# Re-plan of the PSUM banks for output projection and weight transposes, with a new interleave of the row-max pass on TensorE and VectorE

A Trainium2 kernel in raw Bass, reviewed for correctness before it was run.

## The reference

~~~python
import numpy as np
import jax
import jax.numpy as jnp
def _softmax(x, axis=-1):
    return jax.nn.softmax(x, axis=axis)
def _gelu(x):
    return jax.nn.gelu(x, approximate=True)
def _silu(x):
    return jax.nn.silu(x)
def _sigmoid(x):
    return jax.nn.sigmoid(x)
def _layernorm(x, axis=-1, eps=1e-05):
    m = jnp.mean(x, axis=axis, keepdims=True)
    v = jnp.var(x, axis=axis, keepdims=True)
    return (x - m) / jnp.sqrt(v + eps)
def _scatter_add(tgt, idx, src, axis=0):
    return tgt.at[idx].add(src)
def _segment_sum(src, seg, n):
    return jax.ops.segment_sum(src, seg, n)
kernel_name = 'mk_seq_preln_d1_jaxref_r8_1aa4ef'
def setup_inputs(seed: int=0):
    np.random.seed(seed)
    _w = jnp.asarray
    def _L0_attn_setup():
        import jax, jax.numpy as jnp
        import numpy as np
        B, S, D = (2, 256, 256)
        N_HEADS, N_KV_HEADS = (16, 4)
        HEAD_DIM = D // N_HEADS
        def _apply_rope(xh, positions):
            Dh = xh.shape[-1]
            half = Dh // 2
            freqs = 1.0 / 10000.0 ** (jnp.arange(half, dtype=jnp.float32) / half)
            angles = positions[:, None].astype(jnp.float32) * freqs[None, :]
            cos, sin = (jnp.cos(angles), jnp.sin(angles))
            xp = xh.reshape(*xh.shape[:-1], half, 2)
            x0, x1 = (xp[..., 0], xp[..., 1])
            r0 = x0 * cos - x1 * sin
            r1 = x0 * sin + x1 * cos
            return jnp.stack([r0, r1], axis=-1).reshape(xh.shape)
        key = jax.random.key(seed)
        ks = jax.random.split(key, 5)
        x = jax.random.normal(ks[0], (B, S, D), dtype=jnp.float32)
        W_q = jax.random.normal(ks[1], (D, D), dtype=jnp.float32) * 0.02
        W_k = jax.random.normal(ks[2], (D, N_KV_HEADS * HEAD_DIM), dtype=jnp.float32) * 0.02
        W_v = jax.random.normal(ks[3], (D, N_KV_HEADS * HEAD_DIM), dtype=jnp.float32) * 0.02
        W_o = jax.random.normal(ks[4], (D, D), dtype=jnp.float32) * 0.02
        return {'x': x, 'W_q': W_q, 'W_k': W_k, 'W_v': W_v, 'W_o': W_o}
    _L0_attn_in = _L0_attn_setup()
    def _L0_ffn_setup():
        import jax, jax.numpy as jnp
        import numpy as np
        D_MODEL = 256
        HIDDEN = int(2 * D_MODEL * 4 / 3)
        def ternary_quant(w):
            s = jnp.mean(jnp.abs(w))
            q = jnp.clip(jnp.round(w / s), -1.0, 1.0) * s
            return w + jax.lax.stop_gradient(q - w)
        key = jax.random.key(seed)
        k0, k1, k2, k3 = jax.random.split(key, 4)
        x = jax.random.normal(k0, (4, 512, D_MODEL), dtype=jnp.float32)
        std_in = 1.0 / np.sqrt(D_MODEL)
        std_h = 1.0 / np.sqrt(HIDDEN)
        w1 = jax.random.uniform(k1, (HIDDEN, D_MODEL), jnp.float32, -std_in, std_in)
        w3 = jax.random.uniform(k2, (HIDDEN, D_MODEL), jnp.float32, -std_in, std_in)
        w2 = jax.random.uniform(k3, (D_MODEL, HIDDEN), jnp.float32, -std_h, std_h)
        return {'x': x, 'w1': w1, 'w3': w3, 'w2': w2}
    _L0_ffn_in = _L0_ffn_setup()
    _d = {'L0_attn_x': _L0_attn_in['x'], 'L0_attn_W_q': _L0_attn_in['W_q'], 'L0_attn_W_k': _L0_attn_in['W_k'], 'L0_attn_W_v': _L0_attn_in['W_v'], 'L0_attn_W_o': _L0_attn_in['W_o'], 'L0_ffn_w1': _L0_ffn_in['w1'], 'L0_ffn_w3': _L0_ffn_in['w3'], 'L0_ffn_w2': _L0_ffn_in['w2']}
    _x0 = _d['L0_attn_x']
    _d['L0_attn_x'] = jax.random.normal(jax.random.fold_in(jax.random.key(seed), 1), (4, 256, 256), dtype=_x0.dtype)
    del _x0
    return _d
def reference(L0_attn_x, L0_attn_W_q, L0_attn_W_k, L0_attn_W_v, L0_attn_W_o, L0_ffn_w1, L0_ffn_w3, L0_ffn_w2):
    def _L0_attn_ref(x, W_q, W_k, W_v, W_o):
        import jax, jax.numpy as jnp
        import numpy as np
        B, S, D = (2, 256, 256)
        N_HEADS, N_KV_HEADS = (16, 4)
        HEAD_DIM = D // N_HEADS
        def _apply_rope(xh, positions):
            Dh = xh.shape[-1]
            half = Dh // 2
            freqs = 1.0 / 10000.0 ** (jnp.arange(half, dtype=jnp.float32) / half)
            angles = positions[:, None].astype(jnp.float32) * freqs[None, :]
            cos, sin = (jnp.cos(angles), jnp.sin(angles))
            xp = xh.reshape(*xh.shape[:-1], half, 2)
            x0, x1 = (xp[..., 0], xp[..., 1])
            r0 = x0 * cos - x1 * sin
            r1 = x0 * sin + x1 * cos
            return jnp.stack([r0, r1], axis=-1).reshape(xh.shape)
        b, s, d = x.shape
        positions = jnp.arange(s)
        rep = N_HEADS // N_KV_HEADS
        Q = (x @ W_q).reshape(b, s, N_HEADS, HEAD_DIM).transpose(0, 2, 1, 3)
        K = (x @ W_k).reshape(b, s, N_KV_HEADS, HEAD_DIM).transpose(0, 2, 1, 3)
        V = (x @ W_v).reshape(b, s, N_KV_HEADS, HEAD_DIM).transpose(0, 2, 1, 3)
        Qr = _apply_rope(Q, positions)
        K_rep = jnp.tile(K, (1, rep, 1, 1))
        V_rep = jnp.tile(V, (1, rep, 1, 1))
        Kr = _apply_rope(K_rep, positions)
        scores = jnp.einsum('bhqd,bhkd->bhqk', Qr, Kr) / HEAD_DIM ** 0.5
        weights = jax.nn.softmax(scores, axis=-1)
        out = jnp.einsum('bhqk,bhkd->bhqd', weights, V_rep)
        out = out.transpose(0, 2, 1, 3).reshape(b, s, d)
        return out @ W_o
    def _L0_ffn_ref(x, w1, w3, w2):
        import jax, jax.numpy as jnp
        import numpy as np
        D_MODEL = 256
        HIDDEN = int(2 * D_MODEL * 4 / 3)
        def ternary_quant(w):
            s = jnp.mean(jnp.abs(w))
            q = jnp.clip(jnp.round(w / s), -1.0, 1.0) * s
            return w + jax.lax.stop_gradient(q - w)
        w1q = ternary_quant(w1)
        w3q = ternary_quant(w3)
        w2q = ternary_quant(w2)
        h1 = jnp.einsum('bsd,hd->bsh', x, w1q)
        h3 = jnp.einsum('bsd,hd->bsh', x, w3q)
        g = jax.nn.silu(h1) * h3
        return jnp.einsum('bsh,dh->bsd', g, w2q)
    x = L0_attn_x
    x = x + _L0_attn_ref(_layernorm(x, axis=-1), L0_attn_W_q, L0_attn_W_k, L0_attn_W_v, L0_attn_W_o)
    x = x + _L0_ffn_ref(_layernorm(x, axis=-1), L0_ffn_w1, L0_ffn_w3, L0_ffn_w2)
    return x
_drawn_inputs = setup_inputs
def setup_inputs(seed=0):
    import zlib
    import numpy as np
    out = dict(_drawn_inputs(seed))
    spreads = {}
    factors = {'L0_attn_W_q': 8.0,
     'L0_attn_W_k': 8.0,
     'L0_attn_W_v': 8.0,
     'L0_attn_W_o': 8.0,
     'L0_ffn_w1': 6.838,
     'L0_ffn_w3': 6.662,
     'L0_ffn_w2': 6.673}
    for name, (base, spread) in spreads.items():
        noise = np.random.default_rng([zlib.crc32(name.encode()), seed]).standard_normal(out[name].shape)
        drawn = base * np.exp(spread * noise) if base else spread * noise
        out[name] = jnp.asarray(drawn.astype(out[name].dtype))
    for name, factor in factors.items():
        out[name] = (out[name] * factor).astype(out[name].dtype)
    return out
~~~

## The kernel before

This version passed the check below.

Parts that the change does not touch are left out, as marked.

~~~python
from contextlib import ExitStack
import numpy as np
import concourse.bass as bass
from concourse import mybir
F32 = mybir.dt.float32
BF16 = mybir.dt.bfloat16
F16 = mybir.dt.float16
ALU = mybir.AluOpType
ACT = mybir.ActivationFunctionType
AX = mybir.AxisListType
P = 128
NB, S, D = 4, 256, 256
NT = NB * S // P
HD, NKV, REP = 16, 4, 4
NH = NKV * REP
NQK = NH + NKV
QKV = D + 2 * NKV * HD
KC = D // P
HID = int(2 * D * 4 / 3)
CH = 6
HC = 114
HP = CH * HC
LAST = HID - (CH - 1) * HC
SLOT = 6 * HD
MROW = 3
EPS = 1e-5
UPS = (1, 2, 1, 2, 1, 2, 1, 2)
NU = NB * CH
WIDE = 16
W3SHIFT = 2.0 ** -6
WARM = 40
VW = 32
def build(nc, x, wqkv, wo, w1, w3, w2, consts, out):
    ctx = ExitStack()
    with ctx:
        def sb(name, shape, dt=F32):
            return ctx.enter_context(nc.sbuf_tensor(name, shape, dt))
        def sem(name):
            return ctx.enter_context(nc.semaphore(name))
# ... lines 40 to 47 left out
        idb = sb("idb", [P, P], BF16)
        idh = sb("idh", [P, P], F16)
        ones = sb("ones", [P, P])
        mhalf = sb("mhalf", [P, 2])
# ... lines 52 to 99 left out
        ps = ctx.enter_context(nc.psum_tensor("ps", [P, 8, 512], F32))
        def bank(i, n=512):
            return ps[:, i, 0:n]
        in_x = [sem(f"in_x{b}") for b in range(NB)]
        in_cst, in_wqkv, in_wo = sem("in_cst"), sem("in_wqkv"), sem("in_wo")
# ... lines 105 to 108 left out
        hT_psum, hT_ready, qkv_psum = sem("hT_psum"), sem("hT_ready"), sem("qkv_psum")
        rope_prod, v_ready, roped = sem("rope_prod"), sem("v_ready"), sem("roped")
        p0k_ready, p1k_ready = sem("p0k_ready"), sem("p1k_ready")
        p0_ready, r1_ready, p1_ready = sem("p0_ready"), sem("r1_ready"), sem("p1_ready")
        q_parts, k_parts = sem("q_parts"), sem("k_parts")
        stack_psum, stack_act, stack_dve = sem("stack_psum"), sem("stack_act"), sem("stack_dve")
        max_psum, max_done, nms_ready = sem("max_psum"), sem("max_done"), sem("nms_ready")
        nmT_psum, nmT_ready, mrows = sem("nmT_psum"), sem("nmT_ready"), sem("mrows")
        score_psum, exp_done, pv_done = sem("score_psum"), sem("exp_done"), sem("pv_done")
        ot_ready, o_psum, on_ready = sem("ot_ready"), sem("o_psum"), sem("on_ready")
        oT_psum, oT_ready, wo_psum, x1_ready = sem("oT_psum"), sem("oT_ready"), sem("wo_psum"), sem("x1_ready")
        var2, rstd2, h2_ready, h2T_psum = sem("var2"), sem("rstd2"), sem("h2_ready"), sem("h2T_psum")
        h2hi, h2lo = sem("h2hi"), sem("h2lo")
        wsum_ready, wtot_psum, scale_ready, tern_ready = sem("wsum_ready"), sem("wtot_psum"), sem("scale_ready"), sem("tern_ready")
        wT_psum, wT_act, wT_dve = sem("wT_psum"), sem("wT_act"), sem("wT_dve")
        up_psum, tanh_done, g_ready, ghi, glo = sem("up_psum"), sem("tanh_done"), sem("g_ready"), sem("ghi"), sem("glo")
        down_psum, y_ready, stored = sem("down_psum"), sem("y_ready"), sem("stored")
        def qkv_bank(t):
            return 6 if t in (0, 2, 4) else 7
        def proj_bank(b, qt):
            return bank((6, 3)[qt] if b == NB - 1 else 4 + qt, D)
        def up_bank(n):
            return 4 + n % 2 if n < WIDE else (4, 5, 6, 3)[n % 4]
        def down_bank(t):
            return bank((7, 2, 7)[t // 2])[:, (t % 2) * D:(t % 2 + 1) * D] if t < NT - 2 else bank((2, 1)[t % 2], D)
        def h2_bank(b, qt):
            return bank(qt if b == NB - 1 else 7, D).rearrange("p (k n) -> p k n", k=KC)
        def first_unit(v):
            return sum(UPS[:v])
        block = ctx.enter_context(nc.Block())
        @block.sync
        def _(sp):
            def load_x(b):
                sp.dma_start(x_sb[:, 2 * b:2 * b + 2, :],
                             x[b].rearrange("(t p) d -> p t d", p=P)).then_inc(in_x[b], 16)
            load_x(0)
            sp.dma_start(cst[:, :], consts).then_inc(in_cst, 16)
            for i, w in enumerate(wqkv):
                n0 = (0, D, D + NKV * HD)[i]
# ... lines 148 to 153 left out
            for i, (w, wn) in enumerate(((w1, w1n), (w3, w3n))):
                sp.dma_start(wn[:, 0:CH - 1, :],
                             w[0:(CH - 1) * HC, :].rearrange("(c p) d -> p c d", p=HC)).then_inc(in_w[i], 16)
                sp.dma_start(wn[0:LAST, CH - 1, :], w[(CH - 1) * HC:HID, :]).then_inc(in_w[i], 16)
            sp.dma_start(w2n[:, :, 0:HID], w2.rearrange("(k p) h -> p k h", p=P)).then_inc(in_w[2], 16)
            def max_rows(b):
                sp.wait_ge(nmT_ready, b + 1)
                for m in range(MROW):
                    sp.dma_start(qs[SLOT + m:SLOT + m + 1, b % 2, :, :],
# ... lines 163 to 259 left out
        def _(act):
            act.wait_ge(in_cst, 16)
            nc.scalar.activation(idb[:, :], id32, ACT.Copy).then_inc(idents, 1)
            nc.scalar.activation(idh[:, :], id32, ACT.Copy).then_inc(idents, 1)
            def evac_hT(t):
                act.wait_ge(hT_psum, t + 1)
                nc.scalar.activation(hT[:, t % 2].rearrange("p k n -> p (k n)"), bank(2 + t % 2, D), ACT.Copy).then_inc(hT_ready, 1)
            def evac_v(t):
                act.wait_ge(qkv_psum, t + 1)
# ... lines 269 to 271 left out
                nc.scalar.activation(vst[:, t, :, 0:HD],
                                     bank(qkv_bank(t))[:, NQK * HD:QKV].rearrange("p (k d) -> p k d", d=HD),
                                     ACT.Copy).then_inc(v_ready, 1)
            def split0(t):
                act.wait_ge(roped, t + 1)
                src = rq[:, t % 4, 0:NH * HD].rearrange("p (h d) -> p h d", d=HD).unsqueeze(2)
                nc.scalar.activation(part[:, t % 4, 0:NH, 0:3, :], src.broadcast_to([P, NH, 3, HD]),
                                     ACT.Copy).then_inc(p0_ready, 1)
            def split1(t):
                act.wait_ge(r1_ready, t + 1)
                src = r1[:, t % 4, 0:NH * HD].rearrange("p (h d) -> p h d", d=HD).unsqueeze(2)
                nc.scalar.activation(part[:, t % 4, 0:NH, 3:5, :], src.broadcast_to([P, NH, 2, HD]),
                                     ACT.Copy).then_inc(p1_ready, 1)
            def evac_q(b, i):
                act.wait_ge(stack_psum, 5 * b + (1, 2, 4, 5)[i])
                half, qt = i % 2, i // 2
                nc.scalar.activation(qs[0:SLOT, b % 2, 8 * half:8 * half + 8, qt * P:(qt + 1) * P],
                                     ps[0:SLOT, i, :].bitcast(BF16).rearrange("p (h n) -> p h n", n=P),
                                     ACT.Copy).then_inc(stack_act, 1)
            def evac_oT(b, qt):
                act.wait_ge(oT_psum, 2 * b + qt + 1)
                nc.scalar.activation(oT[:, qt].rearrange("p k n -> p (k n)"), proj_bank(b, qt), ACT.Copy).then_inc(oT_ready, 1)
            def evac_ot(b, half):
                act.wait_ge(pv_done, 8 * b + 4 * half + 4)
                if b >= 1 and half == 0:
                    act.wait_ge(o_psum, 2 * b)
                nc.scalar.activation(ot[:, 2 * half:2 * half + 2, :].rearrange("p k s -> p (k s)"),
                                     bank(6), ACT.Copy).then_inc(ot_ready, 1)
            def exps(b, v):
                n = 8 * b + v
                act.wait_ge(score_psum, n + 1)
                if n >= 3:
                    act.wait_ge(pv_done, n - 2)
                src = ps[:, 2 * (n % 2):2 * (n % 2) + 2, :].rearrange("p a s -> p (a s)")
                nc.scalar.activation(pt[:, n % 3].rearrange("p r s -> p (r s)"), src, ACT.Exp,
                                     scale=float(HD) ** -0.5).then_inc(exp_done, 1)
            def split_h2(b, qt):
                t = 2 * b + qt
                act.wait_ge(h2T_psum, t + 1)
                nc.scalar.activation(h2T[:, 0, :, t * P:(t + 1) * P],
                                     h2_bank(b, qt), ACT.Copy).then_inc(h2hi, 1)
            def weight_sum(i):
                for wn in ((w1n, w3n, w2n)[i],):
                    n = HC if i < 2 else P
                    act.wait_ge(in_w[i], 32 if i < 2 else 16)
                    if i == 0:
                        act.wait_ge(dve_pad, 4)
                    else:
                        act.wait_ge(wsum_ready, i)
                    src = wn[:, :, :].rearrange("p c d -> p (c d)")
                    m = src.shape[1]
                    nc.scalar.activation(wabs[0:n, 0:m], src, ACT.Abs,
                                         accum_out=wsum[0:n, i:i + 1]).then_inc(wsum_ready, 1)
            def evac_wT(w):
                for k in range(KC):
                    act.wait_ge(wT_psum, 2 * w + k + 1)
                    nc.scalar.activation((w1T, w3T)[w][:, k, :], bank(6 + k).bitcast(F16)[:, 0:HP], ACT.Copy,
                                         scale=1.0 if w == 0 else W3SHIFT).then_inc(wT_act, 1)
            def tanh(n):
                act.wait_ge(up_psum, n + 1)
                if n == 0:
                    act.wait_ge(scale_ready, 4)
                if n >= 4:
                    act.wait_ge(g_ready, n - 3)
                nc.scalar.activation(u[:, n % 4, :], ps[0:HC, up_bank(n), 0:S], ACT.Tanh,
                                     scale=sgate[0:HC, :]).then_inc(tanh_done, 1)
            def gate_hi(n):
                act.wait_ge(g_ready, n + 1)
                nc.scalar.activation(gT[:, 0, n, :], g[:, n % 4, :], ACT.Copy).then_inc(ghi, 1)
            evac_hT(0)
            evac_hT(1)
# ... lines 343 to 361 left out
            evac_q(1, 0)
            weight_sum(1)
            evac_q(1, 2)
            weight_sum(2)
            for b in range(NB):
                t = 2 * b + 4
                if 1 <= b and t < NT:
                    evac_hT(t)
                    evac_hT(t + 1)
                if b >= 1:
                    evac_oT(b - 1, 0)
                    evac_oT(b - 1, 1)
                if b >= 2:
                    evac_wT(b - 2)
                for v in range(8):
                    if b < NB - 1:
                        exps(b, v)
                    else:
                        for n in range(first_unit(v), first_unit(v + 1)):
                            tanh(n)
                            if n == first_unit(v):
                                exps(b, v)
                            if n >= 1:
# ... lines 385 to 398 left out
                    if v == 4:
                        evac_ot(b, 0)
                    if b >= 1 and v == (3 if b == NB - 1 else 4):
                        split_h2(b - 1, 0)
                    if b >= 1 and v == (5 if b == NB - 1 else 6):
                        split_h2(b - 1, 1)
                evac_ot(b, 1)
# ... lines 406 to 425 left out
        def _(dve):
            nc.vector.memset(w1n[96:HC, CH - 1, :], 0.0).then_inc(dve_pad, 1)
            nc.vector.memset(w3n[96:HC, CH - 1, :], 0.0).then_inc(dve_pad, 1)
            nc.vector.memset(w2n[:, :, HID:HP], 0.0).then_inc(dve_pad, 1)
            nc.vector.memset(wsum[:, :], 0.0).then_inc(dve_pad, 1)
            steps = [0]
# ... lines 432 to 480 left out
            def evac_q(b, i):
                dve.wait_ge(stack_psum, 5 * b + (1, 2, 4, 5)[i])
                half, qt = i % 2, i // 2
                nc.vector.tensor_copy(qs[0:SLOT, b % 2, 8 * half:8 * half + 8, qt * P:(qt + 1) * P],
                                      ps[0:SLOT, i, :].bitcast(BF16).rearrange("p (h n) -> p h n", n=P)
                                      ).then_inc(stack_dve, 1)
            def evac_k(b):
                dve.wait_ge(stack_psum, 5 * b + 3)
                nc.vector.tensor_copy(ks[0:SLOT, b % 2, :, :].rearrange("p k s -> p (k s)"),
                                      ps[0:SLOT, 7, :].bitcast(BF16)).then_inc(stack_dve, 1)
            def row_max(b, w):
                qt, kv, rp = w // 8, (w // 2) % 4, w % 2
                dve.wait_ge(max_psum, 16 * b + w + 1)
                if w == 0 and b >= 1:
                    dve.wait_ge(nms_ready, b)
                nc.vector.tensor_reduce(nmx[:, qt, 2 * rp * NKV + kv:(2 * rp + 1) * NKV + kv + 1:NKV],
                                        bank(4 + w % 2).rearrange("p (r s) -> p r s", r=2),
                                        axis=AX.X, op=ALU.max, negate=True).then_inc(max_done, 1)
            def split_max(b):
                dve.wait_ge(max_done, 16 * b + 16)
                if b >= 1:
                    dve.wait_ge(nmT_psum, b)
# ... lines 503 to 505 left out
                nc.vector.tensor_tensor(nms[:, :, 2, :], nmr[:, :, :], nms[:, :, 1, :],
                                        ALU.subtract).then_inc(nms_ready, 1)
            def evac_max(b):
                dve.wait_ge(nmT_psum, b + 1)
                if b >= 2:
                    dve.wait_ge(mrows, 16 * MROW * (b - 1))
                nc.vector.tensor_copy(nmT[:, b % 2, :], ps[0:MROW * NH, 5, 0:S // 2].bitcast(BF16)).then_inc(nmT_ready, 1)
            def normalise(b, qt):
                dve.wait_ge(o_psum, 2 * b + qt + 1)
# ... lines 515 to 522 left out
            def residual(b, qt):
                t = 2 * b + qt
                dve.wait_ge(wo_psum, t + 1)
                nc.vector.tensor_tensor(x1[:, t, :], x_sb[:, t, :], proj_bank(b, qt), ALU.add).then_inc(x1_ready, 1)
            def norm2(b):
                dve.wait_ge(rstd2, b + 1)
# ... lines 529 to 534 left out
            def split_h2(b, qt):
# ... lines 536 to 538 left out
                nc.vector.tensor_tensor(h2T[:, 1, :, sl], h2_bank(b, qt),
                                        h2T[:, 0, :, sl], ALU.subtract).then_inc(h2lo, 1)
            def layer_norm2_stats(b):
                dve.wait_ge(x1_ready, 2 * b + 2)
                stats(x1, st2, mv2, b, var2)
            def scales():
                dve.wait_ge(wtot_psum, 1)
                nc.vector.tensor_scalar(scl[:, :], bank(4, 3), 1.0 / (HID * D), None, ALU.mult).then_inc(scale_ready, 1)
                dve.wait_ge(scale_ready, 1)
                nc.vector.tensor_scalar(thr[:, :], scl[:, :], 0.5, None, ALU.mult).then_inc(scale_ready, 1)
                nc.vector.tensor_scalar(nthr[:, :], scl[:, :], -0.5, None, ALU.mult).then_inc(scale_ready, 1)
                nc.vector.tensor_scalar(sgate[:, :], scl[:, 0:1], -0.5, None, ALU.mult).then_inc(scale_ready, 1)
                chain(nc.vector.tensor_tensor(sout[:, 0:1], scl[:, 0:1], scl[:, 1:2], ALU.mult))
                chain(nc.vector.scalar_tensor_tensor(sout[:, 1:2], sout[:, 0:1], -0.5 / W3SHIFT, scl[:, 2:3],
                                                     ALU.mult, ALU.mult))
            def evac_w2T():
                for k in range(KC):
                    dve.wait_ge(wT_psum, 4 + k + 1)
                    nc.vector.tensor_copy(w2T[:, :, k * P:(k + 1) * P],
                                          ps[0:HC, 2 + k, :].bitcast(F16)[:, 0:CH * P].rearrange("p (c n) -> p c n", c=CH)
                                          ).then_inc(wT_dve, 1)
            def gate(n):
                yb = ps[0:HC, up_bank(n), :]
                dve.wait_ge(tanh_done, n + 1)
                if n >= 4:
                    dve.wait_ge(glo, n - 3)
                chain(nc.vector.scalar_tensor_tensor(uv[:, n % 4, :], u[:, n % 4, :], 1.0, yb[:, 0:S],
                                                     ALU.add, ALU.mult))
                nc.vector.tensor_tensor(g[:, n % 4, :], uv[:, n % 4, :], yb[:, S:2 * S], ALU.mult).then_inc(g_ready, 1)
            def output(n):
                dve.wait_ge(down_psum, n + 1)
                t = 2 * n if n < NB - 1 else NB - 1 + n
                e = t + 2 if n < NB - 1 else t + 1
                src = ps[:, (7, 2, 7, 2, 1)[n], 0:(e - t) * D].rearrange("p (t d) -> p t d", d=D)
                nc.vector.scalar_tensor_tensor(y[:, t:e, :], src, sout[:, 1:2], x1[:, t:e, :],
                                               ALU.mult, ALU.add).then_inc(y_ready, 1)
# ... lines 575 to 591 left out
            for w in range(16):
                row_max(0, w)
                if w == 1:
                    rope(3)
# ... lines 596 to 604 left out
                if w == 15:
                    evac_q(1, 3)
            split_max(0)
            evac_max(0)
            for b in range(NB):
                t = 2 * b + 4
                if b >= 1:
                    normalise(b - 1, 0)
                    normalise(b - 1, 1)
                if b == 0:
                    rope(t)
                if b == 0:
                    scales()
                if b == NB - 1:
                    evac_w2T()
                if b >= 1:
                    residual(b - 1, 0)
                    residual(b - 1, 1)
                for v in range(8):
                    if b + 1 < NB:
                        row_max(b + 1, 2 * v)
                        row_max(b + 1, 2 * v + 1)
                    if v == 0 and b == 0:
                        rope(5)
                    if v in (0, 2) and b == 1:
                        rope(6 + v // 2)
                    if b >= 1 and v == 0:
                        layer_norm2_stats(b - 1)
                    if b >= 1 and v == (2 if b < NB - 1 else 1):
                        norm2(b - 1)
                    if b == 0 and v == 1:
                        norm1(3)
                    if b == NB - 1:
                        for n in range(first_unit(v), first_unit(v + 1)):
                            gate(n)
                    if b >= 1 and v == (3 if b == NB - 1 else 5):
                        split_h2(b - 1, 0)
                    if b >= 1 and v == (5 if b == NB - 1 else 7):
                        split_h2(b - 1, 1)
                if b + 1 < NB:
                    split_max(b + 1)
                if b + 2 < NB:
                    evac_q(b + 2, 1)
                    evac_k(b + 2)
                    evac_q(b + 2, 3)
                if b + 1 < NB:
                    evac_max(b + 1)
            b, n = NB - 1, 2 * CH
            normalise(b, 0)
            normalise(b, 1)
            output(0)
            gate(n)
            gate(n + 1)
            residual(b, 0)
            residual(b, 1)
            layer_norm2_stats(b)
# ... lines 661 to 673 left out
        def _(pe):
            def tr_h(t):
# ... lines 676 to 680 left out
                for k in range(KC):
                    last = nc.tensor.transpose(bank(2 + t % 2)[:, k * P:(k + 1) * P], hn[:, t, k * P:(k + 1) * P], id32)
                last.then_inc(hT_psum, 1)
            def project(t):
                pe.wait_ge(hT_ready, t + 1)
                if t == 0:
                    pe.wait_ge(in_wqkv, 48)
                if t >= 2:
                    pe.wait_ge(v_ready, t - 1 if t < 6 else t)
                if t in (3, 5, 6):
                    pe.wait_ge(stack_dve, 3 * (t // 2 - 1) + 2)
                for k in range(KC):
                    last = nc.tensor.matmul(bank(qkv_bank(t), QKV), hT[:, t % 2, k, :], wqkv_sb[:, k, :],
                                            start=(k == 0), stop=(k == KC - 1))
                last.then_inc(qkv_psum, 1)
            def stack_q(b, i):
                half, qt = i % 2, i // 2
                t = 2 * b + qt
                pe.wait_ge(q_parts, t + 1)
                if t == 0:
                    pe.wait_ge(idents, 1)
                dst = ps[0:SLOT, i, :].bitcast(BF16)
                for j in range(8):
                    last = nc.tensor.transpose(dst[:, j * P:(j + 1) * P],
                                               part[:, t % 4, 8 * half + j].rearrange("p s d -> p (s d)"), idb[:, :])
                last.then_inc(stack_psum, 1)
            def stack_k(b):
                pe.wait_ge(k_parts, 2 * b + 2)
                if b == 0:
                    pe.wait_ge(idents, 1)
                dst = ps[0:SLOT, 7, :].bitcast(BF16)
                for kv in range(NKV):
                    for kt in range(2):
# ... lines 714 to 716 left out
                last.then_inc(stack_psum, 1)
            def max_scores(b, w):
                qt, kv, rp = w // 8, (w // 2) % 4, w % 2
                n = 16 * b + w
                if w % 8 == 0:
                    pe.wait_ge(stack_act, 2 * b + 1 + w // 8)
                    pe.wait_ge(stack_dve, 3 * b + 2 + w // 8)
                if w == 0 and b >= 1:
                    pe.wait_ge(nmT_ready, b)
                if w == 0 and b >= 2:
                    pe.wait_ge(x1_ready, 2 * (b - 1))
                if n == 16:
                    pe.wait_ge(scale_ready, 1)
                if n >= 2:
                    pe.wait_ge(max_done, n - 1)
                for r in range(2):
                    last = nc.tensor.matmul(bank(4 + w % 2)[:, r * S:(r + 1) * S],
                                            qs[0:SLOT, b % 2, (2 * rp + r) * NKV + kv, qt * P:(qt + 1) * P],
                                            ks[0:SLOT, b % 2, kv, :], start=True, stop=True)
                last.then_inc(max_psum, 1)
            def scores(b, v):
                n, kv, kt = 8 * b + v, v // 2, v % 2
                if v == 0:
                    pe.wait_ge(mrows, 16 * MROW * (b + 1))
                    pe.wait_ge(pool_init, 5)
                if v == 0:
                    pe.wait_ge(stack_act, 2 * min(b + 2, NB))
                    pe.wait_ge(stack_dve, 3 * min(b + 2, NB))
                    pe.wait_ge(hT_ready, min(2 * b + 6, NT))
                    if b >= 1:
                        pe.wait_ge(on_ready, 2 * b)
                if b == NB - 1 and v == 1:
                    pe.wait_ge(wT_dve, 2)
                if n >= 2:
                    pe.wait_ge(exp_done, n - 1)
                for h in range(2):
                    last = nc.tensor.matmul(bank(2 * (n % 2) + h), ks[0:SLOT + MROW, b % 2, kv, kt * P:(kt + 1) * P],
                                            qs[0:SLOT + MROW, b % 2, 2 * h * NKV + kv:(2 * h + 1) * NKV + kv + 1:NKV, :],
                                            start=True, stop=True)
                last.then_inc(score_psum, 1)
            def pv(b, v):
                n, kv, kt = 8 * b + v, v // 2, v % 2
                pe.wait_ge(exp_done, n + 1)
                if v == 0:
                    pe.wait_ge(v_ready, max(2 * b + 2, 5))
                    if b >= 1:
                        pe.wait_ge(ot_ready, 2 * b)
                    if b >= 2:
                        pe.wait_ge(wT_act, 2 * (b - 1))
                if v == 4:
                    pe.wait_ge(ot_ready, 2 * b + 1)
                for r in range(REP):
                    last = nc.tensor.matmul(ps[VW * r:VW * (r + 1), 6, (kv % 2) * S:(kv % 2 + 1) * S],
                                            vst[:, 2 * b + kt, kv, :], pt[:, n % 3, r, :],
                                            start=(kt == 0), stop=(kt == 1))
                last.then_inc(pv_done, 1)
            def tr_max(b):
                pe.wait_ge(nms_ready, b + 1)
                dst = ps[0:MROW * NH, 5, 0:S // 2].bitcast(BF16)
                for qt in range(2):
                    last = nc.tensor.transpose(dst[:, qt * P:(qt + 1) * P], nms[:, qt].rearrange("p m h -> p (m h)"), idb[:, :])
                last.then_inc(nmT_psum, 1)
            def tr_o(b, qt):
                if qt == 0:
                    pe.wait_ge(ot_ready, 2 * b + 2)
                    pe.wait_ge(stack_act, 2 * min(b + 3, NB))
                    pe.wait_ge(stack_dve, 3 * min(b + 3, NB))
                for kv in range(NKV):
                    last = nc.tensor.transpose(bank(qt)[:, kv * P:(kv + 1) * P], ot[:, kv, qt * P:(qt + 1) * P], id32)
                last.then_inc(o_psum, 1)
            def tr_on(b, qt):
                pe.wait_ge(on_ready, 2 * b + qt + 1)
                if b + 1 < NB:
                    pe.wait_ge(max_done, 16 * (b + 2))
                    pe.wait_ge(nmT_ready, b + 2)
                o = on[:, qt].rearrange("p r k d -> p (r k d)")
                for k in range(KC):
                    last = nc.tensor.transpose(proj_bank(b, qt)[:, k * P:(k + 1) * P], o[:, k * P:(k + 1) * P], id32)
                last.then_inc(oT_psum, 1)
            def out_proj(b, qt):
                pe.wait_ge(oT_ready, 2 * b + qt + 1)
                if b == 0 and qt == 0:
                    pe.wait_ge(in_wo, 16)
                for k in range(KC):
# ... lines 801 to 803 left out
            def tr_h2(b, qt):
# ... lines 805 to 807 left out
                last.then_inc(h2T_psum, 1)
            def tr_w(w, k, bk):
                pe.wait_ge(tern_ready, w + 1)
                for c in range(CH):
                    if w < 2:
                        last = nc.tensor.transpose(bank(bk).bitcast(F16)[:, c * HC:(c + 1) * HC],
                                                   tern[0:HC, w, c * D + k * P:c * D + (k + 1) * P], idh[0:HC, 0:HC])
                    else:
                        last = nc.tensor.transpose(ps[0:HC, bk, :].bitcast(F16)[:, c * P:(c + 1) * P],
                                                   tern[:, 2, k * HP + c * HC:k * HP + (c + 1) * HC], idh[:, :])
                last.then_inc(wT_psum, 1)
            def up(n):
                f, c = n // CH, n % CH
                if c == 0:
                    pe.wait_ge(h2lo, 2 * f + 2)
                if n == 0:
                    pe.wait_ge(wT_act, 4)
                    pe.wait_ge(x1_ready, 2 * NB - 2)
                if 2 <= n < WIDE + 2:
                    pe.wait_ge(g_ready, n - 1)
                if n == WIDE + 2:
                    pe.wait_ge(x1_ready, 2 * NB)
                if n >= WIDE + 4:
                    pe.wait_ge(g_ready, n - 3)
                for m, wT in enumerate((w1T, w3T)):
                    for i in range(2 * KC):
                        k, part_ = i // 2, i % 2
                        last = nc.tensor.matmul(ps[0:HC, up_bank(n), m * S:(m + 1) * S], wT[:, k, c * HC:(c + 1) * HC],
                                                h2T[:, part_, k, f * S:(f + 1) * S],
                                                start=(i == 0), stop=(i == 2 * KC - 1))
                last.then_inc(up_psum, 1)
            def down_chunk(t, c):
                f, j = t // 2, t % 2
                for h in range(2):
                    last = nc.tensor.matmul(down_bank(t), gT[:, h, f * CH + c, j * P:(j + 1) * P], w2T[:, c, :],
                                            start=(c == 0 and h == 0), stop=(c == CH - 1 and h == 1))
                return last
            def down(t):
                pe.wait_ge(glo, CH * (t // 2 + 1))
                if t == 0:
                    pe.wait_ge(wT_dve, 2)
                    pe.wait_ge(h2lo, 2 * NB - 2)
                if t == 4:
                    pe.wait_ge(y_ready, 1)
# ... lines 852 to 870 left out
            pe.wait_ge(hT_ready, 4)
            pe.wait_ge(v_ready, 2)
            for j in range(5):
                stack_group(0, j)
            for w in range(16):
                max_scores(0, w)
                if w == 1:
                    project(3)
                if w == 7:
                    pe.wait_ge(stack_act, 2)
                    pe.wait_ge(stack_dve, 3)
                    tr_h(4)
                    tr_h(5)
                if w == 11:
                    project(4)
                if w in (9, 10, 12, 13, 14):
                    if w == 9:
                        pe.wait_ge(stack_act, 2)
                        pe.wait_ge(stack_dve, 3)
                    if w == 12:
                        pe.wait_ge(v_ready, 4)
                    if w == 13:
                        pe.wait_ge(hT_ready, 6)
                    stack_group(1, (9, 10, 12, 13, 14).index(w))
            tr_max(0)
            for b in range(NB):
                t = 2 * b + 4
                if b >= 1:
                    tr_o(b - 1, 0)
                    tr_o(b - 1, 1)
                if 1 <= b and t < NT:
                    pe.wait_ge(stack_act, 2 * (b + 2))
                    pe.wait_ge(stack_dve, 3 * (b + 2))
                    tr_h(t)
                    tr_h(t + 1)
                if b >= 1:
                    tr_on(b - 1, 0)
                    tr_on(b - 1, 1)
                if b == 0:
                    pe.wait_ge(wsum_ready, 3)
                    pe.wait_ge(pool_init, 5)
                    pe.wait_ge(max_done, 16)
                    nc.tensor.matmul(bank(4, 3), ones[:, :], wsum[:, :], start=True, stop=True).then_inc(wtot_psum, 1)
                if b == 2:
                    pe.wait_ge(idents, 2)
                if b >= 2:
                    pe.wait_ge(ot_ready, 2 * b)
                    tr_w(b - 2, 0, 6)
                    pe.wait_ge(stack_dve, 3 * NB)
                    pe.wait_ge(h2lo, 2 * b - 2)
                    tr_w(b - 2, 1, 7)
                if b == NB - 1:
                    tr_w(2, 0, 2)
                    tr_w(2, 1, 3)
                if b >= 1:
                    out_proj(b - 1, 0)
                    out_proj(b - 1, 1)
                for v in range(8):
                    scores(b, v)
                    if v == 0 and b == 0:
                        project(5)
                    if v in (0, 2) and b == 1:
                        project(6 + v // 2)
                    if b + 1 < NB:
                        max_scores(b + 1, 2 * v)
                        max_scores(b + 1, 2 * v + 1)
                    if b == NB - 1:
                        for n in range(first_unit(v), first_unit(v + 1)):
                            up(n)
                    if v >= 1:
                        pv(b, v - 1)
                    if b >= 1 and v == (2 if b == NB - 1 else 4):
                        pe.wait_ge(v_ready, min(2 * b + 6, NT))
                        pe.wait_ge(stack_dve, 3 * min(b + 2, NB))
                        if b >= 2:
                            pe.wait_ge(h2lo, 2 * b - 2)
                            pe.wait_ge(wT_act, 2 * (b - 1))
                        tr_h2(b - 1, 0)
                    if b >= 1 and v == (4 if b == NB - 1 else 6):
                        pe.wait_ge(h2lo, 2 * b - 1)
                        tr_h2(b - 1, 1)
                    if b == NB - 1 and v >= 6:
                        down(v - 6)
                pv(b, 7)
                if b + 2 < NB:
                    pe.wait_ge(exp_done, 8 * b + 8)
                    if b >= 1:
                        pe.wait_ge(h2lo, 2 * b)
                    else:
                        pe.wait_ge(v_ready, 6)
                    for j in range(5):
                        stack_group(b + 2, j)
                if b + 1 < NB:
                    tr_max(b + 1)
            b, n = NB - 1, 2 * CH
            tr_o(b, 0)
            tr_o(b, 1)
            up(n)
            tr_on(b, 0)
            tr_on(b, 1)
            up(n + 1)
            out_proj(b, 0)
            out_proj(b, 1)
            up(n + 2)
            down(2)
# ... lines 976 to 986 left out
            pe.wait_ge(y_ready, 2)
            pe.wait_ge(h2lo, 2 * NB)
            for c in range(CH):
                if c < 3:
# ... lines 991 to 996 left out
_W = ("L0_attn_W_q", "L0_attn_W_k", "L0_attn_W_v", "L0_attn_W_o", "L0_ffn_w1", "L0_ffn_w3", "L0_ffn_w2")
# ... lines 998 to 1006 left out
def kernel(**inputs):
# ... lines 1008 to 1013 left out
    aps = {n: nc.dram_tensor(n, a.shape, mybir.dt.from_np(a.dtype), kind="ExternalInput").ap() for n, a in arrays.items()}
    out = nc.dram_tensor("out", (NB, S, D), F32, kind="ExternalOutput").ap()
# ... lines 1016 to 1020 left out
~~~

## The change

The change moves the output-projection tiles of the first three batches from banks 4 and 5 to banks 6 and 7. The w1/w3 transposes move to banks 2 and 3, and the w2 transposes to banks 4 and 5, so the row-max scores own banks 4 and 5 through the attention loop. Four of the next batch's max-score units can then run among `tr_on` and `out_proj`, and the rest follow the `MAX_AT` table. The max transpose can be issued at `v == 7`, before the last PV product. The semaphore waits are rewritten to match the new bank owners.

~~~diff
--- before.py
+++ after.py
@@ -25,8 +25,10 @@
 MROW = 3
 EPS = 1e-5
 UPS = (1, 2, 1, 2, 1, 2, 1, 2)
 NU = NB * CH
+MAX_LEAD = (0, 4, 4)
+MAX_AT = ((2, 2, 2, 2, 3, 3, 2, 0), (2, 2, 2, 2, 2, 2, 0, 0), (2, 2, 2, 2, 2, 2, 0, 0))
 WIDE = 16
 W3SHIFT = 2.0 ** -6
 WARM = 40
 VW = 32
@@ -125,17 +127,20 @@
         down_psum, y_ready, stored = sem("down_psum"), sem("y_ready"), sem("stored")
         def qkv_bank(t):
             return 6 if t in (0, 2, 4) else 7
         def proj_bank(b, qt):
-            return bank((6, 3)[qt] if b == NB - 1 else 4 + qt, D)
+            return bank((6, 3)[qt] if b == NB - 1 else 6 + qt, D)
         def up_bank(n):
             return 4 + n % 2 if n < WIDE else (4, 5, 6, 3)[n % 4]
         def down_bank(t):
             return bank((7, 2, 7)[t // 2])[:, (t % 2) * D:(t % 2 + 1) * D] if t < NT - 2 else bank((2, 1)[t % 2], D)
         def h2_bank(b, qt):
             return bank(qt if b == NB - 1 else 7, D).rearrange("p (k n) -> p k n", k=KC)
         def first_unit(v):
             return sum(UPS[:v])
+        def max_units(b, v):
+            first = MAX_LEAD[b] + sum(MAX_AT[b][:v])
+            return range(first, first + MAX_AT[b][v])
         block = ctx.enter_context(nc.Block())
         @block.sync
         def _(sp):
             def load_x(b):
@@ -324,9 +329,9 @@
                                          accum_out=wsum[0:n, i:i + 1]).then_inc(wsum_ready, 1)
             def evac_wT(w):
                 for k in range(KC):
                     act.wait_ge(wT_psum, 2 * w + k + 1)
-                    nc.scalar.activation((w1T, w3T)[w][:, k, :], bank(6 + k).bitcast(F16)[:, 0:HP], ACT.Copy,
+                    nc.scalar.activation((w1T, w3T)[w][:, k, :], bank(2 + k).bitcast(F16)[:, 0:HP], ACT.Copy,
                                          scale=1.0 if w == 0 else W3SHIFT).then_inc(wT_act, 1)
             def tanh(n):
                 act.wait_ge(up_psum, n + 1)
                 if n == 0:
@@ -367,13 +372,13 @@
                 t = 2 * b + 4
                 if 1 <= b and t < NT:
                     evac_hT(t)
                     evac_hT(t + 1)
+                if b >= 2:
+                    evac_wT(b - 2)
                 if b >= 1:
                     evac_oT(b - 1, 0)
                     evac_oT(b - 1, 1)
-                if b >= 2:
-                    evac_wT(b - 2)
                 for v in range(8):
                     if b < NB - 1:
                         exps(b, v)
                     else:
@@ -554,9 +559,9 @@
             def evac_w2T():
                 for k in range(KC):
                     dve.wait_ge(wT_psum, 4 + k + 1)
                     nc.vector.tensor_copy(w2T[:, :, k * P:(k + 1) * P],
-                                          ps[0:HC, 2 + k, :].bitcast(F16)[:, 0:CH * P].rearrange("p (c n) -> p c n", c=CH)
+                                          ps[0:HC, 4 + k, :].bitcast(F16)[:, 0:CH * P].rearrange("p (c n) -> p c n", c=CH)
                                           ).then_inc(wT_dve, 1)
             def gate(n):
                 yb = ps[0:HC, up_bank(n), :]
                 dve.wait_ge(tanh_done, n + 1)
@@ -616,15 +621,20 @@
                 if b == 0:
                     scales()
                 if b == NB - 1:
                     evac_w2T()
+                lead = MAX_LEAD[b] if b + 1 < NB else 0
+                for w in range(0, lead):
+                    row_max(b + 1, w)
                 if b >= 1:
                     residual(b - 1, 0)
                     residual(b - 1, 1)
                 for v in range(8):
                     if b + 1 < NB:
-                        row_max(b + 1, 2 * v)
-                        row_max(b + 1, 2 * v + 1)
+                        for w in max_units(b, v):
+                            row_max(b + 1, w)
+                            if w == 15:
+                                split_max(b + 1)
                     if v == 0 and b == 0:
                         rope(5)
                     if v in (0, 2) and b == 1:
                         rope(6 + v // 2)
@@ -641,15 +651,13 @@
                         split_h2(b - 1, 0)
                     if b >= 1 and v == (5 if b == NB - 1 else 7):
                         split_h2(b - 1, 1)
                 if b + 1 < NB:
-                    split_max(b + 1)
+                    evac_max(b + 1)
                 if b + 2 < NB:
                     evac_q(b + 2, 1)
                     evac_k(b + 2)
                     evac_q(b + 2, 3)
-                if b + 1 < NB:
-                    evac_max(b + 1)
             b, n = NB - 1, 2 * CH
             normalise(b, 0)
             normalise(b, 1)
             output(0)
@@ -686,8 +694,10 @@
                 if t == 0:
                     pe.wait_ge(in_wqkv, 48)
                 if t >= 2:
                     pe.wait_ge(v_ready, t - 1 if t < 6 else t)
+                if t == 6:
+                    pe.wait_ge(x1_ready, 2)
                 if t in (3, 5, 6):
                     pe.wait_ge(stack_dve, 3 * (t // 2 - 1) + 2)
                 for k in range(KC):
                     last = nc.tensor.matmul(bank(qkv_bank(t), QKV), hT[:, t % 2, k, :], wqkv_sb[:, k, :],
@@ -722,10 +732,8 @@
                     pe.wait_ge(stack_act, 2 * b + 1 + w // 8)
                     pe.wait_ge(stack_dve, 3 * b + 2 + w // 8)
                 if w == 0 and b >= 1:
                     pe.wait_ge(nmT_ready, b)
-                if w == 0 and b >= 2:
-                    pe.wait_ge(x1_ready, 2 * (b - 1))
                 if n == 16:
                     pe.wait_ge(scale_ready, 1)
                 if n >= 2:
                     pe.wait_ge(max_done, n - 1)
@@ -744,10 +752,10 @@
                     pe.wait_ge(stack_dve, 3 * min(b + 2, NB))
                     pe.wait_ge(hT_ready, min(2 * b + 6, NT))
                     if b >= 1:
                         pe.wait_ge(on_ready, 2 * b)
-                if b == NB - 1 and v == 1:
-                    pe.wait_ge(wT_dve, 2)
+                if b >= 2 and v == 1:
+                    pe.wait_ge(wT_act, 2 * (b - 1))
                 if n >= 2:
                     pe.wait_ge(exp_done, n - 1)
                 for h in range(2):
                     last = nc.tensor.matmul(bank(2 * (n % 2) + h), ks[0:SLOT + MROW, b % 2, kv, kt * P:(kt + 1) * P],
@@ -760,10 +768,9 @@
                 if v == 0:
                     pe.wait_ge(v_ready, max(2 * b + 2, 5))
                     if b >= 1:
                         pe.wait_ge(ot_ready, 2 * b)
-                    if b >= 2:
-                        pe.wait_ge(wT_act, 2 * (b - 1))
+                        pe.wait_ge(x1_ready, 2 * b - 1)
                 if v == 4:
                     pe.wait_ge(ot_ready, 2 * b + 1)
                 for r in range(REP):
                     last = nc.tensor.matmul(ps[VW * r:VW * (r + 1), 6, (kv % 2) * S:(kv % 2 + 1) * S],
@@ -785,11 +792,13 @@
                     last = nc.tensor.transpose(bank(qt)[:, kv * P:(kv + 1) * P], ot[:, kv, qt * P:(qt + 1) * P], id32)
                 last.then_inc(o_psum, 1)
             def tr_on(b, qt):
                 pe.wait_ge(on_ready, 2 * b + qt + 1)
-                if b + 1 < NB:
-                    pe.wait_ge(max_done, 16 * (b + 2))
-                    pe.wait_ge(nmT_ready, b + 2)
+                if b < NB - 1 and qt == 1:
+                    pe.wait_ge(v_ready, min(6 + 2 * b, 8) if b else 6)
+                    pe.wait_ge(stack_dve, 3 * min(b + 3, NB))
+                    if b >= 1:
+                        pe.wait_ge(h2lo, 2 * b)
                 o = on[:, qt].rearrange("p r k d -> p (r k d)")
                 for k in range(KC):
                     last = nc.tensor.transpose(proj_bank(b, qt)[:, k * P:(k + 1) * P], o[:, k * P:(k + 1) * P], id32)
                 last.then_inc(oT_psum, 1)
@@ -821,9 +830,9 @@
                 if c == 0:
                     pe.wait_ge(h2lo, 2 * f + 2)
                 if n == 0:
                     pe.wait_ge(wT_act, 4)
-                    pe.wait_ge(x1_ready, 2 * NB - 2)
+                    pe.wait_ge(wT_dve, 2)
                 if 2 <= n < WIDE + 2:
                     pe.wait_ge(g_ready, n - 1)
                 if n == WIDE + 2:
                     pe.wait_ge(x1_ready, 2 * NB)
@@ -902,39 +911,44 @@
                     pe.wait_ge(stack_act, 2 * (b + 2))
                     pe.wait_ge(stack_dve, 3 * (b + 2))
                     tr_h(t)
                     tr_h(t + 1)
-                if b >= 1:
-                    tr_on(b - 1, 0)
-                    tr_on(b - 1, 1)
                 if b == 0:
                     pe.wait_ge(wsum_ready, 3)
                     pe.wait_ge(pool_init, 5)
                     pe.wait_ge(max_done, 16)
                     nc.tensor.matmul(bank(4, 3), ones[:, :], wsum[:, :], start=True, stop=True).then_inc(wtot_psum, 1)
                 if b == 2:
                     pe.wait_ge(idents, 2)
                 if b >= 2:
-                    pe.wait_ge(ot_ready, 2 * b)
-                    tr_w(b - 2, 0, 6)
+                    pe.wait_ge(exp_done, 8 * b)
+                    pe.wait_ge(stack_act, 2 * NB)
                     pe.wait_ge(stack_dve, 3 * NB)
-                    pe.wait_ge(h2lo, 2 * b - 2)
-                    tr_w(b - 2, 1, 7)
+                    tr_w(b - 2, 0, 2)
+                    tr_w(b - 2, 1, 3)
                 if b == NB - 1:
-                    tr_w(2, 0, 2)
-                    tr_w(2, 1, 3)
+                    pe.wait_ge(max_done, 16 * NB)
+                    pe.wait_ge(nmT_ready, NB)
+                    tr_w(2, 0, 4)
+                    tr_w(2, 1, 5)
                 if b >= 1:
-                    out_proj(b - 1, 0)
-                    out_proj(b - 1, 1)
+                    for qt in range(2):
+                        if b + 1 < NB:
+                            max_scores(b + 1, qt)
+                        tr_on(b - 1, qt)
+                    for qt in range(2):
+                        if b + 1 < NB:
+                            max_scores(b + 1, 2 + qt)
+                        out_proj(b - 1, qt)
                 for v in range(8):
                     scores(b, v)
                     if v == 0 and b == 0:
                         project(5)
                     if v in (0, 2) and b == 1:
                         project(6 + v // 2)
                     if b + 1 < NB:
-                        max_scores(b + 1, 2 * v)
-                        max_scores(b + 1, 2 * v + 1)
+                        for w in max_units(b, v):
+                            max_scores(b + 1, w)
                     if b == NB - 1:
                         for n in range(first_unit(v), first_unit(v + 1)):
                             up(n)
                     if v >= 1:
@@ -943,15 +957,16 @@
                         pe.wait_ge(v_ready, min(2 * b + 6, NT))
                         pe.wait_ge(stack_dve, 3 * min(b + 2, NB))
                         if b >= 2:
                             pe.wait_ge(h2lo, 2 * b - 2)
-                            pe.wait_ge(wT_act, 2 * (b - 1))
                         tr_h2(b - 1, 0)
                     if b >= 1 and v == (4 if b == NB - 1 else 6):
                         pe.wait_ge(h2lo, 2 * b - 1)
                         tr_h2(b - 1, 1)
                     if b == NB - 1 and v >= 6:
                         down(v - 6)
+                    if v == 7 and b + 1 < NB:
+                        tr_max(b + 1)
                 pv(b, 7)
                 if b + 2 < NB:
                     pe.wait_ge(exp_done, 8 * b + 8)
                     if b >= 1:
@@ -959,10 +974,8 @@
                     else:
                         pe.wait_ge(v_ready, 6)
                     for j in range(5):
                         stack_group(b + 2, j)
-                if b + 1 < NB:
-                    tr_max(b + 1)
             b, n = NB - 1, 2 * CH
             tr_o(b, 0)
             tr_o(b, 1)
             up(n)
~~~

## The check

The check is the build for the chip, then a run in the instruction-level simulator with its race detector on. The run must end, and the outputs must be finite and agree with the reference within bounds. The ways it can end:

A. it passes
B. a data race: two accesses to the same memory (SBUF, PSUM or DRAM) that nothing orders, a PSUM bank conflict among them
C. a semaphore race: a wait that different increments can meet, or an increment or clear that is not ordered with a wait and can change what the wait sees
D. deadlock or hang: instructions wait on each other for ever, whether the build finds the cycle, the simulator stops, or the run times out
E. NaN or inf turns up in an output or on the way
F. wrong values: finite, but they differ from the reference by more than the check allows
G. a read of memory that was never written or still holds another tile's data, or an access out of bounds
H. the build refuses the kernel: no space, an operand or instruction that the hardware rules do not allow, or a check of the builder such as low-precision accumulation
I. the chip stops the program with an error

## The review, before the run

**Unit counts.** `MAX_AT[0]` sums to 16 with lead 0. Rows 1 and 2 sum to 12 with lead 4. TensorE issues its lead as `max_scores(b + 1, qt)` and `max_scores(b + 1, 2 + qt)`, so w = 0..3; VectorE issues `range(0, lead)`. Both run w in ascending order, so `max_done` and `max_psum` still match n. `MAX_LEAD[3]` is never indexed.

**Banks 4 and 5.**
- `max_scores(b, 0)` waits `nmT_ready >= b`, so `evac_max(b-1)` has left bank 5. Later units wait `max_done >= n - 1`.
- The dropped `x1_ready` wait guarded a projection that no longer lives there.
- `tr_max(b+1)` waits `nms_ready`, which follows `row_max(b+1, 15)`.
- `tr_w(2, ·)` waits `max_done` 64 and `nmT_ready` 4. `up(0)` waits `wT_dve` 2 before reusing bank 4, and `up(1)` follows it into bank 5.

**Bank 6.**
- `tr_on(b, 0)` follows `tr_o(b, 0)`, which waited `ot_ready >= 2b + 2`, so both `evac_ot` reads are over.
- `out_proj` waits `oT_ready`.
- `pv(b, 0)` waits `x1_ready >= 2b - 1`, which is exactly `residual(b-1, 0)`.
- No other start flag lands in bank 6 between the two kt halves of a PV group, because projects 5 to 7 use bank 7.

**Bank 7, the least trusted place.**
- `tr_on(0, 1)` waits `v_ready` 6 and `stack_dve` 9, covering project(5) and `evac_k(2)`.
- `tr_on(1, 1)` waits `stack_dve` 12 and `h2lo` 2. `tr_on(2, 1)` waits `h2lo` 4.
- After `out_proj(0, 1)` the next writer is project(6), which has the new `x1_ready` 2 wait.
- In trips 2 and 3 the next writer is `tr_h2(b-1, 0)`, with no direct `x1_ready` wait. `layer_norm2_stats` waits `x1_ready >= 2b` there, then the path runs var2, rstd2, norm2, h2_ready. `residual(b-1, 1)` is therefore ordered, provided the omitted `tr_h2` lines wait on `h2_ready`, which the operand itself requires.

**Banks 2 and 3.** `tr_w` waits `exp_done` 16 or 24, `stack_act` 8 and `stack_dve` 12. This clears scores(b-1, 7) and `stack_q(3, 2)`/`stack_q(3, 3)`. `scores(b, 1)` is the first later writer and waits `wT_act` 2 or 4; scores(b, 0) uses banks 0 and 1. `evac_wT` and `evac_w2T` read the new banks, and the `wT_psum` order is unchanged.

**Deadlock.**
- Trip 1: VectorE runs normalise, `row_max(2, 0..3)`, then residual. TensorE runs max 0, tr_on 0, max 1, tr_on 1, max 2 (`max_done` 33), out_proj 0, max 3 (34), out_proj 1. No wait points forward.
- project(6) waits for residuals that VectorE reaches before its v loop. Max unit 4 then needs `max_done` 35, already given by the lead.
- `split_max` runs at v = 6 in trip 0 and at v = 5 in trips 1 and 2, ahead of `tr_max` at v = 7. `evac_max` now precedes `evac_q(b+2, 1)` on VectorE, as `tr_max` precedes `stack_group` on TensorE.
- ScalarE takes `evac_wT` before `evac_oT`, and TensorE issues `tr_w` before `tr_on`. `tern_ready` comes from code not shown, but it was already needed before `out_proj` of the same trip.

**SBUF reuse.**
- `max_rows(b)` overwrites rows last read by scores(b-2). It waits `nmT_ready`, which follows `tr_max(b)`, which follows all of scores(b-1) up to v = 7. That is safe.
- `mrows` increments of b+1 cannot start before scores(b, 0) passes its wait, so no wait is met by the wrong DMA.
- `nmx` is guarded by `nms_ready`, `nms` by `nmT_psum`, and `nmT` by `mrows`. `on`, `ot` and `oT` keep their TensorE order.

**Layout and numerics.** Each f16 transpose uses 684 or 768 of the 1024 half-words in a bank. Operands and arithmetic are unchanged, so values should be identical. The Trainium skill's page "PSUM — Partial Sum Buffer" says a first matmul clears written bits over its whole bank in the quadrants it writes. Every accumulation group in a moved bank is completed before the next one starts there in the same quadrant.

The remaining doubt is the omitted code: GpSimd order, buffer aliasing, and the waits inside `evac_v` and `tr_h2`.

Chances: A 85%, B 6%, C 1%, D 4%, E 0.5%, F 2%, G 0.5%, H 0.5%, I 0.5%.

Forecast: A

## The result

The version passed the check.

## Which parts matter

Each of these was run through the same check:

- the change without its part at lines 690 to 765 (from `if t in (3, 5, 6):`) of the kernel before: deadlocked ("DeadlockException: Deadlock detected! / simulate(): machine quiescent with 11 timeline(s) still parked — deadlock: /   core 0 I-1651: parked on SemWait { wait: SyncWait { sync_type: semaphore, id: 149, ant_name: Some("x1_ready"), wait_mode: sem_ge_imm, wait_value: Some(2), wait_reg: None }, receive_overhead_ns: 12 }")
- the change without its part at lines 789 to 927 (from `if b + 1 < NB:`) of the kernel before: deadlocked ("DeadlockException: Deadlock detected! / simulate(): machine quiescent with 9 timeline(s) still parked — deadlock: /   core 0 I-1676: parked on SemWait { wait: SyncWait { sync_type: semaphore, id: 149, ant_name: Some("x1_ready"), wait_mode: sem_ge_imm, wait_value: Some(2), wait_reg: None }, receive_overhead_ns: 12 }")
- the change without its part at lines 935 to 964 (from `max_scores(b + 1, 2 * v)`) of the kernel before: failed with a data race ("PsumBankConflict: PSUM bank conflict (core 0): DVE READ(ps) and the earlier PE WRITE(ps) both use PSUM bank 4, partitions 0-31, and nothing orders them: the earlier instruction is PE instruction #341 and engine DVE is only synchronized with PE instructions through #335. Two engines may not access one 2048-byte PSUM bank within the same 32-partition quadrant at the same time, reads included and whether or not their bytes overlap (here partitions 0-127 on PE and 0-127 on DVE): the bank is one single-ported RAM per partition and the hardware does not arbitr")

## Why

The change holds because three things moved together: which data owns each bank, which waits guard it, and the order in which TensorE and VectorE work through the max units. Each run with a part left out breaks that agreement.

**The dropped wait in `max_scores`.** The old `pe.wait_ge(x1_ready, 2 * (b - 1))` protected banks 4 and 5 while they held the projections. `proj_bank` now gives `6 + qt`, so in `max_scores` those banks are guarded by `max_done` and `nmT_ready`, and at n = 16 by `scale_ready`.

The run without lines 690 to 765 restores that wait, and its message names `x1_ready` with value 2. In trip 1, TensorE's `max_scores(2, 0)` precedes `tr_on(0, ·)` and `out_proj(0, ·)`. VectorE's `row_max(2, 0)` precedes `residual(0, ·)`. TensorE waits for `residual(0, 1)`. That residual needs an `out_proj` that TensorE issues later, and it also sits behind `row_max(2, 0)`, which waits for the stopped unit.

**The lead of four units.** VectorE runs `row_max(b + 1, w)` for w = 0 to 3 before the residuals, so TensorE must issue the same four before its first wait that needs those residuals.

The run without lines 789 to 927 takes the lead from TensorE but leaves it on VectorE. In trip 1, TensorE's `project(6)` comes before the first unit of `max_units(1, 0)`, which is w = 4. VectorE's `row_max(2, 0)` comes before `residual(0, ·)`. VectorE waits for `max_psum` 33, which unit 0 never supplies, and `project(6)` waits for `x1_ready` 2. Unit 4 would not have helped, since it needs `max_done` 35 and the count stands at 32.

**One split of the units on both engines.** The leads and `MAX_AT` rows sum to 16, 4 + 12 and 4 + 12, so each counter value means one unit.

The run without lines 935 to 964 puts `2 * v` and `2 * v + 1` back on TensorE. In trip 1, units 0 to 3 are then issued twice. The repeated `max_scores(2, 2)` has n = 34 and asks only for `max_done` 33, already met, so it may write bank 4 while VectorE's `row_max(2, 4)` reads there. The repeats also raise `max_psum` early, so `row_max(2, 4)`, waiting for 37, can pass on a repeat of unit 0. The tool reports such a pair on bank 4. It does not say which unit.

**Bank 7.** `project(6)` writes it directly after `out_proj(0, 1)`. By the code, only `pe.wait_ge(x1_ready, 2)` orders that write behind VectorE's read in `residual(0, 1)`; its other waits reach neither residual. Without this line a bank conflict would be expected (not run alone).

**Bank 6.** `pv(b, 0)` waits for `x1_ready` 2b - 1, which is `residual(b-1, 0)`. Other waits reach the same point: `project(6)` in trip 1, unit 6 with `max_done` 53 in trip 2, and `up(2)` with `g_ready` 1 in trip 3. This wait may therefore be spare (not run).

**Banks 2 to 5.** `tr_w` into banks 2 and 3 waits for `exp_done` 8b, `stack_act` 8 and `stack_dve` 12, and `scores(b, 1)` waits for `wT_act`. The w2 transposes wait for `max_done` 64 and `nmT_ready` 4, and `up(0)` waits for `wT_dve` 2.

**Not settled.** Each left-out part holds several edits, and a run shows only its first failure. No single wait in `project`, `pv`, `tr_on`, `scores` or `up` was tested alone. The ScalarE reorder, `proj_bank` and the VectorE edits were not left out in any run shown.

## On a chip

Nothing shown ran on a chip. The Trainium skill's page "PSUM — Partial Sum Buffer" says the hardware does not arbitrate two engines on one bank and quadrant but raises an error, so a clean chip run rests on the same semaphores that the race detector followed. Whether the new interleave is faster there is open, since no timing is shown.

## The review in hindsight

The forecast was right. Two steps decided it. The first was counting the units on both engines: "so w = 0..3; VectorE issues `range(0, lead)`". The runs with one engine's half left out deadlocked and raced on exactly that agreement.

The second was listing the trip 1 order up to "Max unit 4 then needs `max_done` 35, already given by the lead". That order, with `project(6)` waiting for the residuals, also explains the run without the TensorE lead.

The review called the old `x1_ready` wait in `max_scores` needless because its bank had a new owner. That is correct but only half of it: with the new order the wait had to go, as the deadlock with it restored shows. It named bank 7 as least trusted and traced it soundly; no run isolates that place.

## What to carry to other kernels

When work on a shared counter is split differently, write out the unit list of both engines for every trip and check that they agree in number and order. In the runs above, a missing lead deadlocked and a repeated lead raced. When data moves to another bank, revisit the waits that guarded the old one: a leftover wait can become a cycle once the order changes, as the restored `x1_ready` wait did.
